# A change to a kernel

A Trainium2 kernel in raw Bass. Each change is traced through the code before it is run; then its result is given, and at the end why.

## The inputs

From the reference program:

~~~python
kernel_name = 'mk_gnn_resnorm_d2_gnn_r32_1728c5'
~~~

The reference program's inputs, by name, type and shape:

~~~text
x: float32 [3125, 64]
src: int32 [103125]
dst: int32 [103125]
edge_attr_32: float32 [103125, 32]
L0_gnn_u: float32 [16, 1]
L0_gnn_W1: float32 [97, 128]
L0_gnn_b1: float32 [128]
L0_gnn_W2: float32 [128, 64]
L0_gnn_b2: float32 [64]
L1_gnn_W_emb: float32 [32, 64]
L1_gnn_b_emb: float32 [64]
L1_gnn_Wl: float32 [3, 64, 64]
L1_gnn_bl: float32 [3, 64]
L1_gnn_Wr: float32 [3, 64, 64]
L1_gnn_br: float32 [3, 64]
L1_gnn_We: float32 [3, 64, 64]
L1_gnn_att: float32 [3, 64]
L1_gnn_bias: float32 [3, 64]
~~~

## The kernel

This version passes the check below. Parts that the changes do not touch are left out, as marked.

~~~python
from contextlib import ExitStack
import concourse.bass as bass
import concourse.mybir as mybir
F32, BF16, I32, U32 = mybir.dt.float32, mybir.dt.bfloat16, mybir.dt.int32, mybir.dt.uint32
ALU, ACT, AX = mybir.AluOpType, mybir.ActivationFunctionType, mybir.AxisListType
ENG = mybir.EngineType
P = 128
NODES, EDGES = 3125, 103125
EC, C, HID, LAYERS = 32, 64, 128, 3
G = 24
NG = 34
T = G * NG
ROWS = T * P
NT = 25
NPAD = NT * P
ACCW = NPAD + P
LO = 64
HI = NPAD // LO
HL = HI + LO
RW = EC + 1
QUARTERS = 4
STEPS = T // QUARTERS // 4
QROWS = ROWS // QUARTERS
BAT = 8
SC = C + 2
# ... lines 26 to 34 left out
def alone(eng, k):
    eng.sem_inc(k.passed, 1)
# ... lines 37 to 43 left out
def setup(nc, k, d):
    with ExitStack() as c:
        def sb(name, shape, dt=F32):
            return c.enter_context(nc.sbuf_tensor(name, shape, dt))
        def sem(name):
            return c.enter_context(nc.semaphore(name))
# ... lines 50 to 62 left out
        last_ps = [c.enter_context(nc.psum_tensor(f"last_ps{h}", [P, 512], F32)) for h in range(2)]
        wc_ps = c.enter_context(nc.psum_tensor("wc_ps", [P, 512], F32))
        wx_ps = c.enter_context(nc.psum_tensor("wx_ps", [P, 512], F32))
        block = c.enter_context(nc.Block())
        @block.sync
        def _(sp):
# ... lines 69 to 94 left out
        def _(pool):
# ... lines 96 to 120 left out
        def _(dve):
# ... lines 122 to 163 left out
        def _(pe):
            pe.wait_ge(dstf_ready, 1)
            pe.wait_ge(const_ready, 9)
            for h in range(2):
                half = slice(h * T // 2, (h + 1) * T // 2)
                pe.matmul(base_ps[h][:, 0:T // 2], k.ones[0:1, 0:P], dst_f[0:1, half], start=True, stop=True)
                mm = pe.matmul(last_ps[h][:, 0:T // 2], k.ones[0:1, 0:P], last_f[:, half], start=True, stop=True)
            mm.then_inc(base_ready, 1)
            pe.wait_ge(weights_in, 16 * 19)
            pe.matmul(wc_ps[:, 0:LAYERS * C], emb4[:], we[:].rearrange("p l n -> p (l n)"), start=True, stop=True)
            pe.matmul(wx_ps[0:C + 1, 0:LAYERS * C], embx[:], we[:].rearrange("p l n -> p (l n)"),
                      start=True, stop=True).then_inc(wc_ready, 1)
# ... lines 176 to 178 left out
def histogram(nc, k, d):
    with ExitStack() as c:
        def sb(name, shape, dt=F32):
            return c.enter_context(nc.sbuf_tensor(name, shape, dt))
        def sem(name):
            return c.enter_context(nc.semaphore(name))
# ... lines 185 to 190 left out
        cps = c.enter_context(nc.psum_tensor("counts_ps", [P, 512], F32))
        ops = c.enter_context(nc.psum_tensor("offset_ps", [P, 512], F32))
        block = c.enter_context(nc.Block())
        @block.vector
        def _(dve):
            step = chain(dve, dve_step)
            dve.tensor_copy(values[:, 0:HI, :], b3(k.iota_b[:, 0:HI], G))
            step(dve.tensor_copy(values[:, HI:HL, :], b3(k.iota_b[:], G)))
            with dve.Fori(0, NG // 2) as i:
                for u in range(2):
                    t = bass.ds((2 * i + u) * G, G)
                    dve.wait_ge(oh_used, 2 * i + u + 1)
                    dve.tensor_tensor(oh[u][:, 0:HI, :], values[:, 0:HI, :], rep(k.hi[:, t], HI), ALU.is_equal)
                    dve.tensor_tensor(oh[u][:, HI:HL, :], values[:, HI:HL, :], rep(k.lo[:, t], LO), ALU.is_equal)\
                        .then_inc(oh_ready, 1)
            dve.wait_ge(counted, 1)
            step(dve.tensor_copy(counts[:], cps[0:HI, 0:LO]))
            dve.tensor_tensor_scan(upto[:], k.ones[0:HI, 0:LO], counts[:], 0.0, ALU.mult, ALU.add).then_inc(upto_ready, 1)
            dve.wait_ge(upto_ready, 1)
            dve.wait_ge(off_ready, 1)
            step(dve.tensor_tensor(upto[:], upto[:], counts[:], ALU.subtract))
            dve.tensor_scalar(k.count_ring[0][:, 0, :], upto[:], ops[0:HI, 0:1], None, ALU.add).then_inc(table_ready, 1)
            dve.wait_ge(turned, 1)
            dve.tensor_copy(k.start_n[:], ops[:, 64:64 + NT])
            dve.tensor_copy(k.count_n[:], ops[:, 128:128 + NT])
        @block.tensor
        def _(pe):
            pe.matmul(cps[0:HI, 0:LO], k.sum_rows[0:1, SC - 1:SC].to_broadcast([1, HI]),
                      k.ones[0:1, 0:LO], start=True, stop=False, skip_group_check=True)
            pe.sem_inc(oh_used, 2)
            with pe.Fori(0, NG // 2) as i:
                for u in range(2):
                    pe.wait_ge(oh_ready, 2 * i + u + 1)
                    for j in range(G):
                        mm = pe.matmul(cps[0:HI, 0:LO], oh[u][:, 0:HI, j], oh[u][:, HI:HL, j],
                                       start=False, stop=False, skip_group_check=True)
                    mm.then_inc(oh_used, 1)
            pe.wait_ge(oh_used, NG + 2)
            pe.matmul(cps[0:HI, 0:LO], k.sum_rows[0:1, SC - 1:SC].to_broadcast([1, HI]),
                      k.ones[0:1, 0:LO], start=False, stop=True, skip_group_check=True).then_inc(counted, 1)
            pe.wait_ge(upto_ready, 1)
            pe.matmul(ops[0:HI, 0:1], k.upper[:], upto[:, LO - 1:LO], start=True, stop=True).then_inc(off_ready, 1)
            pe.wait_ge(table_in, 32)
            pe.wait_ge(table_ready, 1)
            pe.transpose(ops[:, 64:64 + NT], rows_of[:, 0, :], k.ident[0:NT, 0:NT])
            pe.transpose(ops[:, 128:128 + NT], rows_of[:, 1, :], k.ident[0:NT, 0:NT]).then_inc(turned, 1)
        @block.sync
        def _(sp):
            sp.wait_ge(table_ready, 1)
            sp.dma_start(d.tables[0].rearrange("(h l) -> h l", l=LO), k.count_ring[0][:, 0, :]).then_inc(table_out, 16)
            sp.dma_start(d.tables[1].rearrange("(h l) -> h l", l=LO), counts[:]).then_inc(table_out, 16)
            sp.wait_ge(table_out, 32)
            for m in range(2):
                sp.dma_start(rows_of[:, m, :], d.tables[m].rearrange("(i p) -> i p", p=P)).then_inc(table_in, 16)
def sort(nc, k, d):
    with ExitStack() as c:
# ... lines 247 to 250 left out
        def sem(name):
            return c.enter_context(nc.semaphore(name))
# ... lines 253 to 257 left out
        rank, before = sb("rank", [P, BAT]), sb("before", [P, BAT])
# ... lines 259 to 268 left out
        block = c.enter_context(nc.Block())
        B3 = G // BAT
        @block.sync
        def _(sp):
            with sp.Fori(0, NG // 2) as i:
                for u in range(2):
                    g = 2 * i + u
                    sp.wait_ge(rows_free, g + 1)
                    sp.dma_start(rows[u][:, :, 0:EC], d.attr[:, bass.ds(g * G, G), :]).then_inc(rows_in[u], 16)
        @block.gpsimd
        def _(pool):
            pool.sem_inc(rows_free, 2)
            def both(i, first):
                for u in range(2):
# ... lines 283 to 287 left out
                    for j in range(G):
                        if at_once and j % BAT == 0:
                            pool.wait_ge(place_ready, j // BAT + 1)
                        if j == BAT and not (first and u == 0):
                            pool.wait_ge(scattered[1 - u], 16 * G * (i + u))
                            pool.sem_inc(rows_free, 1)
# ... lines 294 to 299 left out
            pool.wait_ge(scattered[1], 16 * G * (NG // 2))
        @block.vector
        def _(dve):
            dve.tensor_copy(ident_b[:], k.ident[:]).then_inc(ident_ready, 1)
            with dve.Fori(0, NG // 2) as i:
                for u in range(2):
# ... lines 306 to 308 left out
                    dve.scalar_tensor_tensor(rows[u][:, :, EC], k.hi[:, bass.ds(g * G, G)], float(LO),
                                             k.lo[:, bass.ds(g * G, G)], ALU.mult, ALU.add).then_inc(src_ready, 1)
                    for q in range(B3):
                        b = B3 * g + q
                        dve.wait_ge(delta_ready, b + 1)
                        for j in range(BAT):
# ... lines 315 to 317 left out
                            if j:
                                dve.wait_ge(ring_ready, BAT * b + j)
# ... lines 320 to 330 left out
                        dve.tensor_tensor(picked[:], lp[:].rearrange("p (j n) -> p j n", n=LO),
                                          oh[u][:, q * BAT:(q + 1) * BAT, HI:HL], ALU.mult).then_inc(picked_ready, 1)
# ... lines 333 to 339 left out
        def _(act):
            act.sem_inc(found, 1)
            with act.Fori(0, NG * B3) as b:
                act.wait_ge(hi_turned, b + 1)
                act.wait_ge(found, b + 1)
                act.activation(hi_t[:], hp[0:HI, :].rearrange("p (j n) -> p j n", n=P), ACT.Copy).then_inc(hi_ready, 1)
        @block.tensor
        def _(pe):
            pe.wait_ge(ident_ready, 1)
            pe.sem_inc(source_used, 2)
            with pe.Fori(0, NG // 2) as i:
                for u in range(2):
# ... lines 352 to 355 left out
                    for q in range(B3):
                        b = B3 * g + q
                        for j in range(BAT):
                            mm = pe.transpose(hp[0:HI, j * P:(j + 1) * P], oh[u][:, q * BAT + j, 0:HI], ident_b[:])
                        mm.then_inc(hi_turned, 1)
                        for j in range(BAT):
                            mm = pe.matmul(dp[0:HI, j * LO:(j + 1) * LO], oh[u][:, q * BAT + j, 0:HI],
                                           oh[u][:, q * BAT + j, HI:HL], start=True, stop=True, skip_group_check=True)
                        mm.then_inc(delta_ready, 1)
                        for j in range(BAT):
                            if j % 4 == 0:
                                pe.wait_ge(source_used, 2 * b + j // 4 + 1)
                            mm = pe.matmul(bp[j // 4][:, (j % 4) * P:(j % 4 + 1) * P],
                                           rows[u][:, q * BAT + j, EC:EC + 1].to_broadcast([P, P]), k.ident[:],
                                           start=True, stop=True, skip_group_check=True)
                            if j % 4 == 3:
                                mm.then_inc(source_ready, 1)
                        pe.wait_ge(hi_ready, b + 1)
                        pe.wait_ge(ring_ready, BAT * (b + 1))
                        for j in range(BAT):
                            mm = pe.matmul(lp[:, j * LO:(j + 1) * LO], hi_t[:, j, :], k.count_ring[u][:, q * BAT + j, :],
                                           start=True, stop=True, skip_group_check=True)
                        mm.then_inc(found, 1)
def scan(nc, k, d):
    R = 3
    W = 4 * P
    with ExitStack() as c:
# ... lines 383 to 386 left out
        def sem(name):
            return c.enter_context(nc.semaphore(name))
# ... lines 389 to 407 left out
        block = c.enter_context(nc.Block())
        def in_steps(eng, step, peel=0):
            def at_step(i, q):
                def of(q, n):
# ... lines 412 to 424 left out
        def _(sp):
            with sp.Fori(0, LOOPS) as i:
                for r in range(R):
                    n = R * i + r
                    sp.wait_ge(attr_copied, n + 1)
                    sp.wait_ge(src_turned, n + 1)
                    sp.dma_start(rin[r][:, None], src_v[:, bass.ds(n, 1)]).then_inc(loaded[r], 16)
        @block.gpsimd
        def _(pool):
            pool.sem_inc(attr_copied, R)
            with pool.Fori(0, LOOPS) as i:
                for r in range(R):
                    pool.wait_ge(attr_turned, R * i + r + 1)
                    pool.wait_ge(loaded[r], 16 * (i + 1))
                    alone(pool, k)
                    pool.tensor_copy(attr[r][:].rearrange("p k (g c) -> p g k c", c=EC),
                                     rin[r][:].rearrange("p g (k c) -> p g k c", c=RW)[:, :, :, 0:EC])\
                        .then_inc(attr_copied, 1)
        @block.tensor
        def _(pe):
            pe.sem_inc(src_turned, R)
            pe.sem_inc(attr_turned, R)
            pe.sem_inc(flags_spread, R)
            pe.sem_inc(back_ready, R)
            def step(a, b, c):
                if a:
# ... lines 451 to 453 left out
                    for q in range(4):
                        mm = pe.transpose(srow_ps[0:QUARTERS, q:W:4], rin[r][:, :, q * RW + EC], k.ident[:])
                    mm.then_inc(src_turned, 1)
                if b:
# ... lines 458 to 463 left out
                    for q in range(4):
                        mm = pe.transpose(attr_ps[r][:, q:W:4], attr[r][:, q, :], k.ident[:])
                    mm.then_inc(attr_turned, 1)
                if c:
# ... lines 468 to 472 left out
                    for q in range(4):
                        mm = pe.transpose(sback[:, q * P:(q + 1) * P], sm[r][:, q:W:4], k.ident[:])
                    mm.then_inc(back_ready, 1)
# ... lines 476 to 478 left out
        def _(act):
            act.sem_inc(src_copied, 1)
            act.sem_inc(back_copied, 1)
            act.sem_inc(bar_ready, 1)
            act.wait_ge(init, 1)
            def step(a, b, c):
                if a:
# ... lines 486 to 490 left out
                    act.activation(src_row[r][:, 1:W + 1], srow_ps[0:QUARTERS, :], ACT.Copy).then_inc(src_copied, 1)
                if b:
# ... lines 493 to 496 left out
                    act.activation(bar[:], flags_ps[:], ACT.Copy, bias=-BIG, scale=BIG).then_inc(bar_ready, 1)
                if c:
# ... lines 499 to 504 left out
                    act.activation(rout[r][:, :, :, EC:2 * EC].rearrange("p g k c -> p k g c"),
                                   sback[:].rearrange("p (k g c) -> p k g c", k=4, c=EC), ACT.Copy).then_inc(back_copied, 1)
# ... lines 507 to 513 left out
        def _(dve):
# ... lines 515 to 519 left out
            dve.sem_inc(scanned, R)
            dve.sem_inc(flags_made, R)
# ... lines 522 to 549 left out
def nodes(nc, k, d):
    NF = 3 * EC + 2
    CH = [range(4 * c, min(4 * c + 4, NT)) for c in range((NT + 3) // 4)]
    with ExitStack() as c:
# ... lines 554 to 557 left out
        def sem(name):
            return c.enter_context(nc.semaphore(name))
# ... lines 560 to 562 left out
        cross, bar, some, per = sb("cross", [P, NT]), sb("bar_n", [P, NT]), sb("some", [P, NT]), sb("per", [P, NT])
# ... lines 564 to 577 left out
        block = c.enter_context(nc.Block())
        @block.sync
        def _(sp):
            for g in range(QUARTERS - 1):
                row = (g + 1) * QROWS - 1
                sp.dma_start(seam[:, g, :], d.runs[row, :].partition_broadcast(P)).then_inc(seam_in, 16)
        @block.gpsimd
        def _(pool):
            pool.wait_ge(at_ready, 1)
            for i in range(NT):
                pool.indirect_dma_start(run[:, i, :], None, d.runs,
                                        bass.IndirectOffsetOnAxis(at_i[:, i:i + 1].bitcast(U32), 0)).then_inc(gathered, 16)
        @block.vector
        def _(dve):
# ... lines 592 to 607 left out
            dve.wait_ge(gathered, 16 * NT)
# ... lines 609 to 617 left out
            dve.tensor_tensor(feat[:, :, 2 * EC:3 * EC], feat[:, :, 0:EC], b3(per[:], EC), ALU.mult).then_inc(feat_ready, 1)
# ... lines 619 to 622 left out
            dve.tensor_tensor(k.x[:], k.x[:], rep(k.b2[:], NT), ALU.add).then_inc(x_ready, 1)
# ... lines 624 to 629 left out
            dve.wait_ge(y_used, len(CH))
            norm(dve, step, k, z, k.x, mean, var, var_ready, std_ready, 1).then_inc(x_ready, 1)
        @block.scalar
        def _(act):
            def copy_features(n):
# ... lines 635 to 638 left out
                act.activation(ft[n % 2][:, 0:w], ft_ps[n % 2][0:NF, 0:w], ACT.Copy).then_inc(ft_ready, 1)
# ... lines 640 to 650 left out
            for n, tiles in enumerate(CH):
                w = len(tiles) * P
                act.wait_ge(x_turned, n + 1)
                act.activation(k.hT[0:C, tiles[0] * P:tiles[0] * P + w], t_ps[0:C, 0:w], ACT.Copy).then_inc(x_copied, 1)
        @block.tensor
        def _(pe):
            pe.wait_ge(feat_ready, 1)
            for i in range(NT):
                mm = pe.matmul(mean_ps[0:EC, 0:1], feat[:, i, 0:EC], k.ones[:, 0:1], start=(i == 0), stop=(i == NT - 1))
            mm.then_inc(sums_ready, 1)
            def turn_features(n):
                if n >= 2:
                    pe.wait_ge(ft_ready, n - 1)
                for j, i in enumerate(CH[n]):
                    mm = pe.transpose(ft_ps[n % 2][0:NF, j * P:(j + 1) * P], feat[:, i, :], k.ident[:])
                mm.then_inc(ft_turned, 1)
# ... lines 667 to 675 left out
            for n, tiles in enumerate(CH):
                w = len(tiles)
                if n + 2 < len(CH):
                    turn_features(n + 2)
                if n + 1 < len(CH):
# ... lines 681 to 684 left out
                for j in range(w):
                    mm = pe.matmul(y_ps[:, j * C:(j + 1) * C], h1[n % 2][:, j * P:(j + 1) * P], k.w2[:],
                                   start=True, stop=True, skip_group_check=True)
                mm.then_inc(y_done, 1)
# ... lines 689 to 691 left out
                              start=True, stop=True).then_inc(loop_ready, 1)
            pe.wait_ge(x_ready, 2)
            for n, tiles in enumerate(CH):
                if n:
                    pe.wait_ge(x_copied, n)
# ... lines 697 to 755 stand in the diff
    PART = [slice(0, 12), slice(12, NT)]
    with ExitStack() as c:
        def sb(name, shape, dt=F32):
            return c.enter_context(nc.sbuf_tensor(name, shape, dt))
        fp = [c.enter_context(nc.psum_tensor(f"fin_ps{b}", [P, 512], F32)) for b in range(2)]
        tp = [c.enter_context(nc.psum_tensor(f"hT_ps{b}", [P, 512], F32)) for b in range(4)]
        sums, el = sb("sums", [P, NT, SC]), sb("el", [P, NT, C])
        top = sb("top", [P, NT])
        w2, den = sb("w_pair", [P, 2, NT]), sb("den", [P, NT])
        block = c.enter_context(nc.Block())
        STEPS_F = 9
        @block.tensor
        def _(pe):
            for n, tiles in enumerate(CH):
                if n >= 2:
                    if n % 2:
                        pe.wait_ge(s.sums_copied_a, N // 2 * l + n // 2)
                    else:
                        pe.wait_ge(s.sums_copied, (N - N // 2) * l + n // 2)
                for j, i in enumerate(tiles):
                    mm = pe.transpose(fp[n % 2][:, j * SC:(j + 1) * SC], k.acc[0:SC, i * P:(i + 1) * P], k.ident[0:SC, 0:SC])
                mm.then_inc(s.sums_turned, 1)
            for n, tiles in enumerate(CH):
                if n in (0, 3):
                    pe.wait_ge(s.h_ready, 2 * l + n // 3 + 1)
                if n >= 4:
                    pe.wait_ge(s.h_copied, N * l + n - 3)
                if n in (0, 3) or n >= 4:
                    alone(pe, k)
                for j, i in enumerate(tiles):
                    mm = pe.transpose(tp[n % 4][0:C, j * P:(j + 1) * P], k.h[:, i, :], k.ident[:])
                mm.then_inc(s.h_turned, 1)
        @block.scalar
        def _(act):
            for n, tiles in enumerate(CH):
                if n % 2:
                    w = len(tiles)
                    act.wait_ge(s.sums_turned, N * l + n + 1)
                    act.activation(sums[:, tiles[0]:tiles[0] + w, :],
                                   fp[1][:, 0:w * SC].rearrange("p (i n) -> p i n", n=SC), ACT.Copy).then_inc(s.sums_copied_a, 1)
            act.wait_ge(s.pair_ready, l + 1)
            act.activation(w2[:], w2[:], ACT.Exp).then_inc(s.pair_exp, 1)
        @block.vector
        def _(dve):
            done = [0]
            def step(ins):
                done[0] += 1
                ins.then_inc(s.finish_step, 1)
                dve.wait_ge(s.finish_step, STEPS_F * l + done[0])
            for n, tiles in enumerate(CH):
                if n % 2 == 0:
                    w = len(tiles)
                    dve.wait_ge(s.sums_turned, N * l + n + 1)
                    dve.tensor_copy(sums[:, tiles[0]:tiles[0] + w, :],
                                    fp[0][:, 0:w * SC].rearrange("p (i n) -> p i n", n=SC)).then_inc(s.sums_copied, 1)
            dve.wait_ge(s.sums_copied, (N - N // 2) * (l + 1))
            dve.wait_ge(s.sums_copied_a, N // 2 * (l + 1))
# ... lines 813 to 821 left out
            for t in PART:
# ... lines 823 to 825 left out
                dve.sem_inc(s.h_ready, 1)
            for n, tiles in enumerate(CH):
                w = len(tiles) * P
                dve.wait_ge(s.h_turned, N * l + n + 1)
                dve.tensor_scalar(k.hT[0:C, tiles[0] * P:tiles[0] * P + w], tp[n % 4][0:C, 0:w], k.bias_c[:, 0:1],
                                  k.low[0:C, 0:1], ALU.add, ALU.max).then_inc(s.h_copied, 1)
            assert done[0] == STEPS_F
def output(nc, k, d):
    with ExitStack() as c:
# ... lines 835 to 837 left out
        block = c.enter_context(nc.Block())
        full = NODES // P
        @block.vector
        def _(dve):
            step = chain(dve, dve_step)
            step(dve.tensor_tensor(k.x[:], k.x[:], k.h[:], ALU.add))
            step(dve.tensor_tensor(k.x[:], k.x[:], rep(k.bias[:], NT), ALU.add))
            norm(dve, step, k, k.x, k.h, mean, var, var_ready, std_ready, 1).then_inc(z_ready, 1)
        @block.scalar
        def _(act):
            act.wait_ge(var_ready, 1)
            act.activation(var[:], var[:], ACT.Sqrt).then_inc(std_ready, 1)
        @block.sync
        def _(sp):
            sp.wait_ge(z_ready, 1)
            sp.dma_start(d.out[0:full * P, :].rearrange("(i p) n -> p i n", p=P), k.h[:, 0:full, :]).then_inc(out_done, 16)
            sp.dma_start(d.out[full * P:NODES, :], k.h[0:NODES - full * P, full, :]).then_inc(out_done, 16)
            sp.wait_ge(out_done, 32)
def edges(nc, k, d, s, l):
    R = 3
# ... lines 858 to 861 left out
    with ExitStack() as c:
        def sb(name, shape, dt=F32):
            return c.enter_context(nc.sbuf_tensor(name, shape, dt))
        def ps(name):
            return c.enter_context(nc.psum_tensor(name, [P, 512], F32))
# ... lines 867 to 869 left out
        idx = [sb(f"idx{r}", [P, G], I32) for r in range(R)]
# ... lines 871 to 884 left out
        e_ps = [ps(f"e_ps{b}") for b in range(2)]
        agg_ps = [ps(f"agg_ps{b}") for b in range(2)]
        s_ps, w_ps = ps("s_ps"), ps("w_ps")
        st = s_ps[0:G, 0:P]
        cin_ps = s_ps[0:G, P:P + 1]
        res_ps, tail_ps = s_ps[0:SC, 256:256 + G], s_ps[0:SC, 320:320 + G]
# ... lines 891 to 900 stand in the diff
            return l * SLOT[r] + i
        def in_order(eng, one, peel=0):
            one(0, 0)
            with eng.Fori(0, (NG - 1) // R - peel) as i:
                for q in range(1, R + 1):
                    one(*norm_i(i, q))
            for q in range(1, R * peel + 1):
                one(*norm_i((NG - 1) // R - peel, q))
        def in_steps(eng, step):
            def at_step(i, q):
                def of(q, g):
                    return norm_i(i, q) if 0 <= g < NG else None
                g = R * i + q if isinstance(i, int) else R
                step(of(q + 2, g + 2), of(q + 1, g + 1), of(q, g), of(q - 1, g - 1))
            full = (NG - 2 - 1) // R
            at_step(0, -1)
            at_step(0, 0)
            with eng.Fori(0, full) as i:
                for q in range(1, R + 1):
                    at_step(i, q)
            for g in range(R * full + 1, NG + 1):
# ... lines 922 to 931 stand in the diff
                        skip_runtime_bounds_check_because=WIN)
                    if h == 0:
                        sp.wait_ge(s.e_ready, N(i, r) * 3 + 3)
                        sp.dma_start(at[r][:], d.attrt[:, bass.ds(g * (G // 4 * P), G // 4 * P)]).then_inc(s.at_in[r], 16)
                        sp.wait_ge(s.weighted, N(i, r) + 1)
# ... lines 937 to 943 stand in the diff
                pool.wait_ge(s.weighted, N(i, r) + 1)
                pool.wait_ge(s.idx_in[r], (nth(i, r) + 1) * 16)
                alone(pool, k)
                for j in range(gathers(i, r)):
# ... lines 948 to 953 stand in the diff
            def one_hot(i, r):
                dve.wait_ge(s.agg_ready, N(i, r) * NB + 2)
                dve.tensor_tensor(m[r][:], rep(k.iota[:], G), b3(k.loc[:, bass.ds((i * R + r) * G, G)], P), ALU.is_equal)\
                    .then_inc(s.m_ready, 1)
            def loops():
                done = [0]
                def step(ins):
# ... lines 961 to 978 stand in the diff
                dve.scalar_tensor_tensor(e[:], e[:], NEG_SLOPE, e[:], ALU.mult, ALU.max).then_inc(s.e_step, 1)
                dve.wait_ge(s.e_step, n * 2 + 1)
                dve.tensor_tensor(e[:], e[:], rep(k.att[:], G), ALU.mult).then_inc(s.e_step, 1)
                dve.wait_ge(s.e_step, n * 2 + 2)
                dve.tensor_reduce(score[r][:], e[:], AX.X, ALU.add).then_inc(s.score_ready, 1)
            def weights(i, r):
                g, n = i * R + r, N(i, r)
                done = [0]
                def step(ins):
                    done[0] += 1
                    ins.then_inc(s.b_step, 1)
                    dve.wait_ge(s.b_step, n * 12 + done[0])
# ... lines 991 to 997 left out
                dve.tensor_copy(in_last[r][:], k.in_last[:, bass.ds(g * G, G)])
# ... lines 999 to 1002 left out
                step(dve.tensor_tensor_scan(crow[:, 1:G + 1], k.carry_b[:, bass.ds(g * G, G)], top_row, k.carry[:, 0:1],
                                            ALU.add, ALU.max))
                dve.tensor_tensor(cin_row[:], crow[:, 0:G], k.cont_b[:, bass.ds(g * G, G)], ALU.add).then_inc(s.cin_row_ready, 1)
# ... lines 1006 to 1018 left out
                dve.wait_ge(s.agg_ready, n * NB + 2)
# ... lines 1020 to 1022 left out
                dve.sem_inc(s.weighted, 1)
            def carry(i, r):
                g, n = i * R + r, N(i, r)
                done = [0]
                def step(ins):
                    done[0] += 1
                    ins.then_inc(s.c_step, 1)
                    dve.wait_ge(s.c_step, n * 3 + done[0])
                dve.wait_ge(s.tails_ready, n + 1)
                step(dve.tensor_tensor(keep[:], k.single[:, bass.ds(g * G, G)], res_ps, ALU.mult))
                step(dve.tensor_tensor_scan(k.partial[:, 1:G + 1], keep[:], tail_ps, k.partial[:, 0:1], ALU.mult, ALU.add))
                dve.wait_ge(s.agg_ready, n * NB + 14)
# ... lines 1035 to 1037 left out
            def step(mg, a, b, c):
# ... lines 1039 to 1045 left out
                    add(0, *a)
                    add(1, *a)
                if a:
                    add(2, *a)
                    scores(*a)
                if b:
# ... lines 1052 to 1057 stand in the diff
        def _(act):
# ... lines 1059 to 1065 stand in the diff
                        act.wait_ge(s.e_ready, n * 3 + q // 2 + 7)
# ... lines 1067 to 1074 stand in the diff
                        base[:] = nc.values_load_multi_w_load_instructions(
                            k.base_i[0:1, bass.ds(g * G + q * 4, HALF)], engines=[ENG.Activation], min_val=0,
                            max_val=NODES, skip_runtime_bounds_check_because=WIN)[1]
                    act.wait_ge(s.agg_ready, n * NB + q + 1 + 14)
                    for j in range(4):
                        act.wait_ge(s.window_done, n * G + 4 * q + j + 1)
                        alone(act, k)
                        act.activation(k.acc[0:SC, bass.ds(base[4 * (q % 3) + j], P)],
# ... lines 1083 to 1088 stand in the diff
                evacuate(2)
                if b:
                    act.wait_ge(s.dif_ready, N(*b) + 1)
                    act.activation(wt[:], dif[:], ACT.Exp).then_inc(s.weights_done, 1)
                evacuate(3)
                place(1)
                evacuate(4)
                place(2)
# ... lines 1097 to 1110 stand in the diff
                        pe.wait_ge(s.m_ready, n + 1)
                    pe.wait_ge(s.m_evacuated, n * NB + q + 1)
# ... lines 1113 to 1120 stand in the diff
                        pe.wait_ge(s.at_in[r], (nth(*a) + 1) * 16)
                        pe.wait_ge(s.xw_in[r], (nth(*a) + 1) * (16 * G))
                    pe.wait_ge(s.e_used, n * 3 + (2, 1, 3)[q])
                    pe.wait_ge(s.m_evacuated, n * NB + 2 * q + 4)
                    out = e_ps[q % 2]
                    for h in range(2):
                        t = (2 * q + h) * P
                        pe.matmul(out[:, h * 256:(h + 1) * 256], at[r][:, t:t + P], k.bd[:], start=(h == 0), stop=False,
                                  skip_group_check=True)
                    for j in range(BAT):
# ... lines 1131 to 1138 stand in the diff
                    out = agg_ps[q % 2]
                    for j in range(4):
                        pe.matmul(out[0:SC, j * P:(j + 1) * P], sw[r][:, 4 * q + j, :], m[r][:, 4 * q + j, :],
# ... lines 1142 to 1147 stand in the diff
                sum_up(1)
                turn(0)
                if b:
                    pe.wait_ge(s.score_ready, nb + 4)
                    pe.transpose(st, score[rb][:], k.ident[:]).then_inc(s.scores_turned, 1)
                turn(1)
                if b:
                    pe.wait_ge(s.run_ready, nb + 1)
                    alone(pe, k)
                    pe.transpose(top_row, run[:, P - 1:P], k.ident[0:G, 0:G]).then_inc(s.top_turned, 1)
                turn(2)
                if b:
                    pe.wait_ge(s.cin_row_ready, nb + 1)
                    alone(pe, k)
                    pe.matmul(cin_ps, cin_row[:], k.one[0:1, 0:1], start=True, stop=True, skip_group_check=True)\
# ... lines 1163 to 1166 left out
                if b:
                    pe.wait_ge(s.weights_done, nb + 1)
                    pe.wait_ge(s.b_step, nb * 12 + 10)
                    alone(pe, k)
# ... lines 1171 to 1180 left out
                if b:
                    pe.wait_ge(s.weighted, nb + 1 + 3)
                    for j in range(G):
                        mm = pe.matmul(tail_ps[:, j:j + 1], sw[rb][:, j, :],
                                       in_last[rb][:, j:j + 1], start=True, stop=True, skip_group_check=True)
                    mm.then_inc(s.tails_ready, 1)
# ... lines 1187 to 1189 left out
def build(nc, d):
    with ExitStack() as c:
# ... lines 1192 to 1194 left out
        def sem(name):
            return c.enter_context(nc.semaphore(name))
        k.src_i, k.base_i = sb("src_i", [P, T], I32), sb("base_i", [1, T], I32)
        k.x, k.h, k.xlr = sb("x", [P, NT, C]), sb("h", [P, NT, C]), sb("xlr", [P, NT, 2 * C])
        k.partial = sb("partial", [SC, G + 1])
        k.hT, k.acc = sb("hT", [C + 1, NPAD]), sb("acc", [P, ACCW])
# ... lines 1201 to 1204 left out
        k.loop_score, k.biast, k.bias_c = sb("loop_score", [P, NT]), sb("biast", [C, LAYERS]), sb("bias_c", [C, 1])
        k.carry, k.one, k.eq = sb("carry", [1, 1]), sb("one", [1, 1]), sb("eq", [G, P + 1])
        k.sum_rows, k.floor = sb("sum_rows", [G, SC]), sb("floor", [P, LAYERS])
        k.wlr_all, k.bd_all = sb("wlr_all", [C + 1, LAYERS, 2 * C]), sb("bd_all", [P, LAYERS, QUARTERS * C])
        k.att_all, k.bias_all, k.loop_all = (sb(n, [P, LAYERS, C]) for n in ("att_all", "bias_all", "loop_all"))
        k.wlr, k.bd = sb("wlr", [C + 1, 2 * C]), sb("bd", [P, QUARTERS * C])
        k.att, k.bias, k.loop, k.low = sb("att", [P, C]), sb("bias", [P, C]), sb("loop", [P, C]), sb("low", [P, 1])
        k.start_n, k.count_n = sb("start_n", [P, NT]), sb("count_n", [P, NT])
        k.wc = sb("wc", [EC, LAYERS * C])
        k.passed = sem("passed")
        with ExitStack() as early:
# ... lines 1216 to 1218 left out
            k.sq, k.spread = sb1("sq", [P, NT, C]), sb1("spread", [QUARTERS, P])
            with ExitStack() as sorting:
                def sb2(name, shape, dt=F32):
                    return sorting.enter_context(nc.sbuf_tensor(name, shape, dt))
                k.hi, k.lo = sb2("hi", [P, T], BF16), sb2("lo", [P, T], BF16)
                k.earlier, k.upper = sb2("earlier", [P, P]), sb2("upper", [HI, HI])
                k.count_ring = [sb2(f"count_ring{u}", [HI, G, LO]) for u in range(2)]
                setup(nc, k, d)
                histogram(nc, k, d)
                sort(nc, k, d)
# ... lines 1229 to 1235 stand in the diff
        s.scores_turned, s.run_ready, s.top_turned, s.cin_row_ready = sem("scores_turned"), sem("run_ready"), sem("top_turned"), sem("cin_row_ready")
# ... lines 1237 to 1242 stand in the diff
            [sem(f"{n}{r}") for r in range(3)] for n in ("at_in", "xw_in", "gathered", "ids_in", "idx_in"))
        with nc.Block() as block:
            @block.sync
            def _(sp):
                sp.sem_inc(s.m_evacuated, 2)
                sp.sem_inc(s.e_used, 2)
                sp.sem_inc(s.e_ready, 9)
                sp.sem_inc(s.weighted, 3)
                sp.sem_inc(s.score_ready, 3)
                sp.sem_inc(s.agg_evacuated, 2)
# ... lines 1253 to 1259 stand in the diff
        output(nc, k, d)
def kernel(**inputs):
    import numpy as np
    import concourse.bacc as bacc
    from concourse.bass_utils import run_bass_kernel_spmd
# ... lines 1265 to 1267 left out
    def tiles(v):
# ... lines 1269 to 1271 left out
    arrays = dict(
        src=tiles(a["src"]), dst=tiles(a["dst"]),
        dstg=dst.reshape(NG, G, P).transpose(1, 0, 2).reshape(G, NG * P),
        attr=attr.transpose(1, 0, 2),
        attrt=attr.reshape(T // 4, 4, P, EC).transpose(1, 3, 0, 2).reshape(P, T // 4 * P),
        x=np.pad(a["x"], ((0, NPAD - NODES), (0, 0))).reshape(NT, P, C).transpose(1, 0, 2),
        w1=a["L0_gnn_W1"], b1=a["L0_gnn_b1"], w2=a["L0_gnn_W2"], b2=a["L0_gnn_b2"], u=a["L0_gnn_u"],
        wembt=a["L1_gnn_W_emb"].T, bemb=a["L1_gnn_b_emb"].reshape(C, 1), wl=a["L1_gnn_Wl"], bl=a["L1_gnn_bl"],
        wr=a["L1_gnn_Wr"], br=a["L1_gnn_br"], we=a["L1_gnn_We"], att=a["L1_gnn_att"], bias=a["L1_gnn_bias"],
        biast=a["L1_gnn_bias"].T)
    arrays = {n: np.ascontiguousarray(v) for n, v in arrays.items()}
    def given(name):
        v = arrays[name]
        return nc.dram_tensor(f"in_{name}", v.shape, mybir.dt.from_np(v.dtype), kind="ExternalInput").ap()
    d = Named()
    d.src, d.dst, d.dstg, d.attr = given("src"), given("dst"), given("dstg"), given("attr")
# ... lines 1288 to 1290 left out
    d.br, d.we, d.att, d.bias = given("br"), given("we"), given("att"), given("bias")
    d.biast = given("biast")
# ... lines 1293 to 1296 left out
    d.xl_d, d.xr_d = nc.dram_tensor("xl_d", (NPAD, C), F32).ap(), nc.dram_tensor("xr_d", (NPAD + P, C), F32).ap()
# ... lines 1298 to 1300 left out
~~~

## The check

Each version is built for the chip and then run in the instruction-level simulator with its race detector on. The run must end, and the outputs must be finite and agree with the reference within bounds. A version can fail by a data race, a semaphore race, a deadlock, NaN or inf, wrong values, a read of memory that it has not written, or a refusal by the build. The simulator fills memory that was never written with NaN and refuses most reads of bytes that still belong to an earlier tile.

## Change 1, to the kernel above

~~~diff
--- before.py
+++ after.py
@@ -697,59 +697,6 @@
                 for j, i in enumerate(tiles):
                     mm = pe.transpose(t_ps[0:C, j * P:(j + 1) * P], k.x[:, i, :], k.ident[:])
                 mm.then_inc(x_turned, 1)
-def project(nc, k, d, s, l):
-    with ExitStack() as c:
-        pp = [c.enter_context(nc.psum_tensor(f"proj_ps{b}", [P, 512], F32)) for b in range(2)]
-        CH = [range(4 * n, min(4 * n + 4, NT)) for n in range((NT + 3) // 4)]
-        N = len(CH)
-        block = c.enter_context(nc.Block())
-        @block.scalar
-        def _(act):
-            act.activation(k.bd[:], k.bd_all[:, bass.ds(l, 1), :].rearrange("p a n -> p (a n)"), ACT.Copy)
-            for n, tiles in enumerate(CH):
-                if n % 2:
-                    w = len(tiles)
-                    act.wait_ge(s.projected, N * l + n + 1)
-                    act.activation(k.xlr[:, tiles[0]:tiles[0] + w, :],
-                                   pp[1][:, 0:w * P].rearrange("p (i n) -> p i n", n=2 * C), ACT.Copy).then_inc(s.rows_ready_a, 1)
-        @block.vector
-        def _(dve):
-            dve.tensor_copy(k.wlr[:], k.wlr_all[:, bass.ds(l, 1), :].rearrange("p a n -> p (a n)")).then_inc(s.weights_ready, 1)
-            for to, of in ((k.att, k.att_all), (k.bias, k.bias_all), (k.loop, k.loop_all)):
-                dve.tensor_copy(to[:], of[:, bass.ds(l, 1), :].rearrange("p a n -> p (a n)"))
-            dve.tensor_copy(k.low[:], k.floor[:, bass.ds(l, 1)])
-            dve.tensor_copy(k.bias_c[:], k.biast[:, bass.ds(l, 1)])
-            for n, tiles in enumerate(CH):
-                if n % 2 == 0:
-                    w = len(tiles)
-                    dve.wait_ge(s.projected, N * l + n + 1)
-                    dve.tensor_copy(k.xlr[:, tiles[0]:tiles[0] + w, :],
-                                    pp[0][:, 0:w * P].rearrange("p (i n) -> p i n", n=2 * C)).then_inc(s.rows_ready_v, 1)
-        @block.tensor
-        def _(pe):
-            pe.wait_ge(s.weights_ready, l + 1)
-            for n, tiles in enumerate(CH):
-                if n >= 2:
-                    if n % 2:
-                        pe.wait_ge(s.rows_ready_a, (N // 2) * l + n // 2)
-                    else:
-                        pe.wait_ge(s.rows_ready_v, (N - N // 2) * l + n // 2)
-                for j, i in enumerate(tiles):
-                    mm = pe.matmul(pp[n % 2][:, j * P:(j + 1) * P], k.hT[0:C + 1, i * P:(i + 1) * P], k.wlr[:],
-                                   start=True, stop=True, skip_group_check=True)
-                mm.then_inc(s.projected, 1)
-        @block.sync
-        def _(sp):
-            for n, tiles in enumerate(CH):
-                if n % 2:
-                    sp.wait_ge(s.rows_ready_a, (N // 2) * l + n // 2 + 1)
-                else:
-                    sp.wait_ge(s.rows_ready_v, (N - N // 2) * l + n // 2 + 1)
-                t = slice(tiles[0], tiles[-1] + 1)
-                for part, to in ((slice(0, C), d.xl_d), (slice(C, 2 * C), d.xr_d[0:NPAD, :])):
-                    sp.dma_start(to.rearrange("(i p) n -> p i n", p=P)[:, t, :], k.xlr[:, t, part]).then_inc(s.rows_out, 16)
-            sp.wait_ge(s.rows_out, 32 * N * (l + 1))
-            alone(sp, k)
 def finish(nc, k, d, s, l):
     CH = [range(4 * n, min(4 * n + 4, NT)) for n in range((NT + 3) // 4)]
     N = len(CH)
@@ -891,10 +838,27 @@
         top_row = w_ps[0:1, 0:G]
         wt_ps, sh_ps = w_ps[:, 32:32 + G], w_ps[:, 64:64 + G]
         block = c.enter_context(nc.Block())
+        CH = [range(t, min(t + 4, NT)) for t in range(0, NT, 4)]
+        N_CH = len(CH)
+        def copied(eng, n):
+            if n % 2:
+                eng.wait_ge(s.rows_ready_a, N_CH // 2 * l + n // 2 + 1)
+            else:
+                eng.wait_ge(s.rows_ready_v, (N_CH - N_CH // 2) * l + n // 2 + 1)
+        def rows_of_chunk(n):
+            tiles = CH[n]
+            return (k.xlr[:, tiles[0]:tiles[-1] + 1, :],
+                    e_ps[n % 2][:, 0:len(tiles) * P].rearrange("p (j n) -> p j n", n=2 * C))
         def norm_i(i, q):
             return i + q // R, q % R
         def gathers(i, r):
             return G - PAD if isinstance(i, int) and i * R + r == NG - 1 else G
+        def done_with(eng, of, q, tiles, *sems):
+            if skipped(of, q + 1, tiles) and not skipped(of, q, tiles):
+                for sem, per in sems:
+                    eng.sem_inc(sem, (G // tiles - 1 - q) * per)
+        def skipped(of, q, tiles):
+            return q < G // tiles and q * tiles >= gathers(*of)
         def N(i, r):
             return l * NG + i * R + r
         def nth(i, r):
@@ -922,10 +886,13 @@
                 at_step(full, g - R * full)
         @block.sync
         def _(sp):
+            def sources(i, r):
+                sp.wait_ge(s.score_ready, N(i, r) + 1)
+                sp.dma_start(idx[r][:], d.src[:, bass.ds((i * R + r) * G, G)]).then_inc(s.idx_in[r], 16)
             def load(i, r):
                 g = i * R + r
-                sp.wait_ge(s.score_ready, N(i, r) + 1)
-                sp.dma_start(idx[r][:], d.src[:, bass.ds(g * G, G)]).then_inc(s.idx_in[r], 16)
+                if not isinstance(i, int) or g + 1 < NG:
+                    sources(*norm_i(i, r + 1))
                 for h in range(2):
                     _, base = nc.values_load_multi_w_load_instructions(
                         k.base_i[0:1, bass.ds(g * G + h * HALF, HALF)], engines=[ENG.SP], min_val=0, max_val=NODES,
@@ -937,7 +904,17 @@
                         sp.dma_start(ids[r][:], d.dstg[:, bass.ds(g * P, P)]).then_inc(s.ids_in[r], 16)
                     for j in range(HALF):
                         sp.dma_start(xw[r][:, h * HALF + j, :], d.xr_d[bass.ds(base[j], P), :]).then_inc(s.xw_in[r], 16)
-            in_order(sp, load)
+            sources(0, 0)
+            for n, tiles in enumerate(CH):
+                copied(sp, n)
+                t = slice(tiles[0], tiles[-1] + 1)
+                sp.dma_start(d.xl_d.rearrange("(i p) n -> p i n", p=P)[:, t, :], k.xlr[:, t, 0:C]).then_inc(s.xl_out, 16)
+            for part in (slice(0, NT // 2), slice(NT // 2, NT)):
+                sp.dma_start(d.xr_d[0:NPAD, :].rearrange("(i p) n -> p i n", p=P)[:, part, :],
+                             k.xlr[:, part, C:2 * C]).then_inc(s.xr_out, 16)
+            sp.wait_ge(s.xr_out, 32 * (l + 1))
+            alone(sp, k)
+            in_order(sp, load, peel=1)
         @block.gpsimd
         def _(pool):
             def gather(i, r):
@@ -948,6 +925,8 @@
                     pool.indirect_dma_start(xg[r][:, j, :], None, d.xl_d,
                                             bass.IndirectOffsetOnAxis(idx[r][:, j:j + 1].bitcast(U32), 0))\
                         .then_inc(s.gathered[r], 16)
+            pool.wait_ge(s.xl_out, 16 * N_CH * (l + 1))
+            alone(pool, k)
             in_order(pool, gather, peel=1)
         @block.vector
         def _(dve):
@@ -961,18 +940,23 @@
                     done[0] += 1
                     ins.then_inc(s.loop_step, 1)
                     dve.wait_ge(s.loop_step, l * 5 + done[0])
+                copied(dve, N_CH - 2)
+                copied(dve, N_CH - 1)
                 step(dve.tensor_tensor(k.h[:], k.xlr[:, :, 0:C], k.xlr[:, :, C:2 * C], ALU.add))
                 step(dve.tensor_tensor(k.h[:], k.h[:], rep(k.loop[:], NT), ALU.add))
                 step(dve.scalar_tensor_tensor(k.h[:], k.h[:], NEG_SLOPE, k.h[:], ALU.mult, ALU.max))
                 step(dve.tensor_tensor(k.h[:], k.h[:], rep(k.att[:], NT), ALU.mult))
                 step(dve.tensor_reduce(k.loop_score[:], k.h[:], AX.X, ALU.add))
             def add(q, i, r):
+                if skipped((i, r), q, BAT):
+                    return
                 if q == 0:
                     of_slot = SLOT[r] * G - (PAD if r == (NG - 1) % R else 0)
                     dve.wait_ge(s.gathered[r], l * (16 * of_slot) + i * (16 * G) + 16 * gathers(i, r))
                 dve.wait_ge(s.e_ready, N(i, r) * 3 + q + 1 + 9)
                 dve.tensor_tensor(e[:, q * BAT:(q + 1) * BAT, :], e_ps[q % 2][:].rearrange("p (j n) -> p j n", n=C),
                                   xg[r][:, q * BAT:(q + 1) * BAT, :], ALU.add).then_inc(s.e_used, 1)
+                done_with(dve, (i, r), q, BAT, (s.e_used, 1))
             def scores(i, r):
                 n = N(i, r)
                 dve.wait_ge(s.e_used, n * 3 + 3 + 2)
@@ -1052,6 +1036,14 @@
                     carry(*b)
                 if mg and b:
                     one_hot(*mg)
+            dve.tensor_copy(k.wlr[:], k.wlr_all[:, bass.ds(l, 1), :].rearrange("p a n -> p (a n)")).then_inc(s.weights_ready, 1)
+            for to, of in ((k.att, k.att_all), (k.bias, k.bias_all), (k.loop, k.loop_all), (k.bd, k.bd_all)):
+                dve.tensor_copy(to[:], of[:, bass.ds(l, 1), :].rearrange("p a n -> p (a n)"))
+            dve.tensor_copy(k.low[:], k.floor[:, bass.ds(l, 1)])
+            dve.tensor_copy(k.bias_c[:], k.biast[:, bass.ds(l, 1)])
+            for n in range(0, N_CH, 2):
+                dve.wait_ge(s.projected, N_CH * l + n + 1)
+                dve.tensor_copy(*rows_of_chunk(n)).then_inc(s.rows_ready_v, 1)
             in_steps(dve, step)
             alone(dve, k)
         @block.scalar
@@ -1059,7 +1051,7 @@
             base = []
             def step(mg, a, b, c):
                 def evacuate(q):
-                    if not a:
+                    if not a or skipped(a, q, 4):
                         return
                     n = N(*a)
                     if q % 2 == 0:
@@ -1067,8 +1059,9 @@
                     act.wait_ge(s.m_turned, n * NB + q + 1)
                     act.activation(mt[:, 4 * q:4 * q + 4, :], m_ps[q % 2][:].rearrange("p (j n) -> p j n", n=P), ACT.Copy)\
                         .then_inc(s.m_evacuated, 1)
+                    done_with(act, a, q, 4, (s.m_evacuated, 1))
                 def place(q):
-                    if not c:
+                    if not c or skipped(c, q, 4):
                         return
                     n, g = N(*c), c[0] * R + c[1]
                     if q % 3 == 0:
@@ -1083,6 +1076,7 @@
                                        agg_ps[q % 2][0:SC, j * P:(j + 1) * P], ACT.Copy).then_inc(s.window_done, 1)
                     act.wait_ge(s.window_done, n * G + 4 * q + 5)
                     act.sem_inc(s.agg_evacuated, 1)
+                    done_with(act, c, q, 4, (s.agg_evacuated, 1), (s.window_done, 4))
                 place(0)
                 evacuate(0)
                 evacuate(1)
@@ -1097,14 +1091,26 @@
                 evacuate(5)
                 for q in range(3, NB):
                     place(q)
+            for n in range(1, N_CH, 2):
+                act.wait_ge(s.projected, N_CH * l + n + 1)
+                to, of = rows_of_chunk(n)
+                act.activation(to, of, ACT.Copy).then_inc(s.rows_ready_a, 1)
             in_steps(act, step)
         @block.tensor
         def _(pe):
+            pe.wait_ge(s.weights_ready, l + 1)
+            for n, tiles in enumerate(CH):
+                if n >= 2:
+                    copied(pe, n - 2)
+                for j, i in enumerate(tiles):
+                    mm = pe.matmul(e_ps[n % 2][:, j * P:(j + 1) * P], k.hT[0:C + 1, i * P:(i + 1) * P], k.wlr[:],
+                                   start=True, stop=True, skip_group_check=True)
+                mm.then_inc(s.projected, 1)
             def step(mg, a, b, c):
                 if b:
                     nb, rb = N(*b), b[1]
                 def turn(q):
-                    if not a:
+                    if not a or skipped(a, q, 4):
                         return
                     n, r = N(*a), a[1]
                     if q == 0:
@@ -1113,8 +1119,9 @@
                     for j in range(4):
                         mm = pe.transpose(m_ps[q % 2][:, j * P:(j + 1) * P], m[r][:, 4 * q + j, :], k.ident[:])
                     mm.then_inc(s.m_turned, 1)
+                    done_with(pe, a, q, 4, (s.m_turned, 1))
                 def add_up(q):
-                    if not a:
+                    if not a or skipped(a, q, BAT):
                         return
                     n, r = N(*a), a[1]
                     if q == 0:
@@ -1131,8 +1138,9 @@
                         mm = pe.matmul(out[:, j * C:(j + 1) * C], mt[:, q * BAT + j, :], xw[r][:, q * BAT + j, :],
                                        start=False, stop=(j == BAT - 1), skip_group_check=True)
                     mm.then_inc(s.e_ready, 1)
+                    done_with(pe, a, q, BAT, (s.e_ready, 1))
                 def sum_up(q):
-                    if not c:
+                    if not c or skipped(c, q, 4):
                         return
                     n, r = N(*c), c[1]
                     pe.wait_ge(s.agg_evacuated, n * NB + q + 1)
@@ -1142,6 +1150,7 @@
                                   start=(j == 0), stop=False, skip_group_check=True)
                     pe.matmul(out[0:SC, 0:512:P], k.ident[0:SC, 0:SC], carried[:, 4 * q:4 * q + 4], start=False, stop=True,
                               skip_group_check=True).then_inc(s.agg_ready, 1)
+                    done_with(pe, c, q, 4, (s.agg_ready, 1))
                 if c:
                     pe.wait_ge(s.carried_ready, N(*c) + 1)
                 sum_up(0)
@@ -1229,7 +1238,7 @@
             scan(nc, k, d)
             nodes(nc, k, d)
         s.weights_ready, s.projected, s.rows_ready_a, s.rows_ready_v = sem("weights_ready"), sem("projected"), sem("rows_ready_a"), sem("rows_ready_v")
-        s.rows_out, s.sums_turned, s.sums_copied, s.h_ready = sem("rows_out"), sem("sums_turned"), sem("sums_copied"), sem("h_ready")
+        s.xl_out, s.sums_turned, s.sums_copied, s.h_ready = sem("xl_out"), sem("sums_turned"), sem("sums_copied"), sem("h_ready")
         s.h_turned, s.h_copied, s.pair_ready, s.pair_exp = sem("h_turned"), sem("h_copied"), sem("pair_ready"), sem("pair_exp")
         s.finish_step, s.m_ready, s.m_turned, s.m_evacuated = sem("finish_step"), sem("m_ready"), sem("m_turned"), sem("m_evacuated")
         s.e_ready, s.e_used, s.e_step, s.score_ready = sem("e_ready"), sem("e_used"), sem("e_step"), sem("score_ready")
@@ -1237,6 +1246,7 @@
         s.cin_turned, s.dif_ready, s.weights_done, s.weights_turned = sem("cin_turned"), sem("dif_ready"), sem("weights_done"), sem("weights_turned")
         s.scale_ready, s.weighted, s.b_step = sem("scale_ready"), sem("weighted"), sem("b_step")
         s.agg_ready, s.agg_evacuated, s.window_done = sem("agg_ready"), sem("agg_evacuated"), sem("window_done")
+        s.xr_out = sem("xr_out")
         s.loop_step, s.sums_copied_a = sem("loop_step"), sem("sums_copied_a")
         s.tails_ready, s.carried_ready, s.c_step, s.first_id = sem("tails_ready"), sem("carried_ready"), sem("c_step"), sem("first_id")
         s.at_in, s.xw_in, s.gathered, s.ids_in, s.idx_in = (
@@ -1253,7 +1263,6 @@
                 sp.sem_inc(s.agg_ready, 14)
                 sp.sem_inc(s.window_done, 1)
         with nc.Fori(0, LAYERS) as l:
-            project(nc, k, d, s, l)
             edges(nc, k, d, s, l)
             finish(nc, k, d, s, l)
         k.sq = c.enter_context(nc.sbuf_tensor("sq_o", [P, NT, C], F32))
~~~

### Trace

1. The hunks in order.
 - `project` goes, with its two PSUM tensors and its block.
 - `edges` gains `CH`, `copied`, `rows_of_chunk` (banks `e_ps[0]`, `e_ps[1]`), `done_with` and `skipped`.
 - The sync queue gets `sources`, one group ahead; the xl and xr stores on `xl_out` and `xr_out`; and `peel=1`.
 - Pool waits for `xl_out`.
 - The vector engine waits `copied` before `loops`, skips in `add`, and takes over the weight copies (now with `k.bd`) and the even chunks.
 - The scalar engine skips in `evacuate` and `place` and copies the odd chunks.
 - TensorE projects into `e_ps` and skips in `turn`, `add_up` and `sum_up`.
 - `rows_out` becomes `xl_out`; `xr_out` is added; the call of `project` is dropped.

2. Chunk arithmetic. NT = 25, so `CH` has 7 chunks, the last of one tile. The even chunks 0, 2, 4, 6 give 4 increments of `rows_ready_v` a layer; the odd ones 1, 3, 5 give 3 of `rows_ready_a`. `copied(5)` waits for 3l+3 and `copied(6)` for 4l+4, the layer ends. `projected` gives 7 a layer, matching `N_CH * l + n + 1`. A full chunk is 4·128 fp32 = 512 columns, one bank.

3. Can the projection overwrite a bank still being read? For n = 2, TensorE waits `copied(pe, 0)`; for n = 6, `copied(pe, 4)`. Chunks 5 and 6 have no direct wait before `add_up` reuses the banks. But `add_up` waits for `xw_in`, and the sync queue starts those loads only after `copied(sp, n)` for all seven chunks and `sp.wait_ge(s.xr_out, 32 * (l + 1))`. That chain orders both copies before the reuse.

4. Who writes `k.bd` before `add_up` reads it? `weights_ready` comes from the `wlr` copy, before the `k.bd` copy, so it does not cover it. The load chain does: `copied(sp, 6)` needs the vector engine's chunk-6 copy, later on that strict FIFO, and `xw_in` follows it. In `loops`, `copied(dve, N_CH - 1)` waits on the vector engine's own last chunk copy, after the copies to `k.loop` and `k.att`. Where the step calls `loops` is left out.

5. DRAM order. The xl stores raise `xl_out` by 7·16 a layer, and Pool waits `16 * N_CH * (l + 1)`, the full total. The two xr stores give 32 and the sync queue waits for 32(l+1). Both waits require all the layer's increments, which is the completion rule of the Trainium skill's DMA page.

6. Does reading `idx` ahead deadlock or overwrite? `sources` for group g+1 waits `score_ready >= N+2`. With the initial 3 this needs groups up to g-2 scored, and g-2 is the previous user of slot (g+1)%3. Its score follows its gather, so the old indices are finished with. Nothing in scoring g-2 needs load g. With `peel=1` the loop runs i = 0..9, up to g = 30; the integers then give 31, 32, 33, and `g + 1 < NG` stops sources for 34.

7. Which batches are skipped? T is 816 tiles; 103125 edges fill 805 tiles and part of one more. Group 33 begins at tile 792, so 14 of its tiles hold edges. The line defining `PAD` is left out; the arithmetic and its use in `gathers` suggest 10. Then `skipped` with 4 tiles is true for q = 4 and 5 (16 and 20 >= 14), and with BAT it is true for q = 2. `in_steps` has full = 10, so group 33 reaches every stage as the integer (11, 0). Symbolic groups get 24 and skip nothing.

8. Do the totals stay right? By 4: at q = 3, `(6 - 1 - 3) * 1` = 2 is added, so 4 + 2 = 6. By BAT: at q = 1, 1 is added, so 2 + 1 = 3. `window_done` takes 16 + 2·4 = 24. The next layer's bases hold, so no missing count causes a deadlock.

9. Stale values: `e[:, 16:24]` keeps group 32's finite product, and those scores belong to padding at the end. `sum_up` no longer uses tiles 16 to 23, and tile 14 still places a window beyond the last node. No NaN source is visible in the printed lines; the lines of `weights` that are left out cannot be checked.

10. When do the compensating increments fire? In `turn(3)` TensorE executes `mm.then_inc(s.m_turned, 1)` and at once `done_with(pe, a, q, 4, (s.m_turned, 1))`, which is `eng.sem_inc(sem, 2)` with no wait between. The Trainium skill's PSUM page says a sequencer-only increment after an engine instruction waits only for dispatch; it can land while the matmul is in flight. The passing code treats `sem_inc` that way in `place`: it waits `window_done` to `n * G + 4 * q + 5` before `act.sem_inc(s.agg_evacuated, 1)`.

11. Can such an early increment satisfy a real wait? Let n be group 33's `N`. After `turn(2)` `m_turned` is 6n+3. `evacuate(3)` waits for 6n+4. The transposes of `turn(3)` would make it 6n+4, but the loose +2 alone makes it 6n+5. The scalar engine may then read `m_ps[1]` while TensorE still writes it. The wait that meant the transpose can be met by another increment.

12. The other places.
 - `evacuate(3)` puts a loose +2 on `m_evacuated`. With the initial 2, three evacuations give 6n+5, and `add_up(1)` waits for 6n+6; 6n+7 can come before `mt[:, 12:16]` is written.
 - `add_up(1)` puts a loose +1 on `e_ready`. The base is 9, after q = 0 the value is 3n+10, and `add(1)` waits for 3n+11, so the loose increment suffices.
 - `sum_up(3)` has the same shape: 6n+17 before its last matmul, +2 gives 6n+19, and `place(3)` waits for 6n+18.
 - `add(1)` closes: `scores` waits `n * 3 + 3 + 2`, which needs both real additions as well as the loose one.
 - `place(3)` closes, because its completion wait stands before `done_with`.

13. Does any other wait cover step 11? Before the scalar engine's activation for q = 3, the printed waits are the `m_turned` one and, by queue order, earlier work; for `evacuate(3)` these include `dif_ready` of group 32. None names completion of the last transpose. Nothing closes the suspicion.

14. Weighing. The move of the projection, the stores and the skip totals hold. The loose increments fail on `m_turned`, `m_evacuated`, `e_ready` and `agg_ready`, all in the first layer's group 33. Each wait can be met by a sequencer increment instead of the completion it stands for, and a data race on the bank or on `mt` follows from it. The forecast is a semaphore race, reported first at the tail of layer 0; the remaining doubt is whether the detector orders `sem_inc` behind the preceding engine instruction.

Verdict before the run: it fails with a semaphore race (chance of passing: 30 in 100).

### Result

The version failed with a semaphore race.

~~~text
SemaphoreRace: PE (I-9095) increments semaphore 192:m_turned from 202 to 204 and is not ordered after Activation (I-7157)'s wait for it >= 201, which can be met by PE (I-9084) (incremented it to 201) and also by this update: on hardware the wait may pass after either.
~~~

## Trying a fix

Steps 10 and 11 found it: `done_with` after `turn(3)` is the loose 202-to-204 update. The message names `evacuate(2)`'s wait for 201, one earlier than step 11's. Each compensation needs its predecessors complete, so the shared `done_with` should wait, covering step 12's places too.

~~~diff
--- before.py
+++ after.py
@@ -856,5 +856,6 @@
         def done_with(eng, of, q, tiles, *sems):
             if skipped(of, q + 1, tiles) and not skipped(of, q, tiles):
-                for sem, per in sems:
+                for sem, per, first in sems:
+                    eng.wait_ge(sem, N(*of) * (G // tiles * per) + (q + 1) * per + first)
                     eng.sem_inc(sem, (G // tiles - 1 - q) * per)
         def skipped(of, q, tiles):
@@ -957,5 +958,5 @@
                 dve.tensor_tensor(e[:, q * BAT:(q + 1) * BAT, :], e_ps[q % 2][:].rearrange("p (j n) -> p j n", n=C),
                                   xg[r][:, q * BAT:(q + 1) * BAT, :], ALU.add).then_inc(s.e_used, 1)
-                done_with(dve, (i, r), q, BAT, (s.e_used, 1))
+                done_with(dve, (i, r), q, BAT, (s.e_used, 1, 2))
             def scores(i, r):
                 n = N(i, r)
@@ -1060,5 +1061,5 @@
                     act.activation(mt[:, 4 * q:4 * q + 4, :], m_ps[q % 2][:].rearrange("p (j n) -> p j n", n=P), ACT.Copy)\
                         .then_inc(s.m_evacuated, 1)
-                    done_with(act, a, q, 4, (s.m_evacuated, 1))
+                    done_with(act, a, q, 4, (s.m_evacuated, 1, 2))
                 def place(q):
                     if not c or skipped(c, q, 4):
@@ -1077,5 +1078,5 @@
                     act.wait_ge(s.window_done, n * G + 4 * q + 5)
                     act.sem_inc(s.agg_evacuated, 1)
-                    done_with(act, c, q, 4, (s.agg_evacuated, 1), (s.window_done, 4))
+                    done_with(act, c, q, 4, (s.agg_evacuated, 1, 2), (s.window_done, 4, 1))
                 place(0)
                 evacuate(0)
@@ -1120,5 +1121,5 @@
                         mm = pe.transpose(m_ps[q % 2][:, j * P:(j + 1) * P], m[r][:, 4 * q + j, :], k.ident[:])
                     mm.then_inc(s.m_turned, 1)
-                    done_with(pe, a, q, 4, (s.m_turned, 1))
+                    done_with(pe, a, q, 4, (s.m_turned, 1, 0))
                 def add_up(q):
                     if not a or skipped(a, q, BAT):
@@ -1139,5 +1140,5 @@
                                        start=False, stop=(j == BAT - 1), skip_group_check=True)
                     mm.then_inc(s.e_ready, 1)
-                    done_with(pe, a, q, BAT, (s.e_ready, 1))
+                    done_with(pe, a, q, BAT, (s.e_ready, 1, 9))
                 def sum_up(q):
                     if not c or skipped(c, q, 4):
@@ -1151,5 +1152,5 @@
                     pe.matmul(out[0:SC, 0:512:P], k.ident[0:SC, 0:SC], carried[:, 4 * q:4 * q + 4], start=False, stop=True,
                               skip_group_check=True).then_inc(s.agg_ready, 1)
-                    done_with(pe, c, q, 4, (s.agg_ready, 1))
+                    done_with(pe, c, q, 4, (s.agg_ready, 1, 14))
                 if c:
                     pe.wait_ge(s.carried_ready, N(*c) + 1)
~~~

For `m_turned` the new wait is for 202, so the addition comes after the increments that the waits for 201 and 202 count. The initial values 0, 2, 9, 2, 14, 2 and 1 give the exact count already due at every call, and the issuing engine itself produces it, so no deadlock should arise. Totals stay the same. A wrong offset, or a fault in later layers or left-out lines that the first stop hid, is the remaining risk; passing is likely. Chance of passing: 84 in 100.

The patched version passed the check.

The run confirms that the patched version passes; it was not run on a chip. The patch cures the fault: each bare addition now follows completion of the real increments before it. TensorE now waits out `turn(3)`, `add_up(1)` and `sum_up(3)` before going on, and the scalar engine waits out `evacuate(3)`. "Each compensation needs its predecessors complete" is too wide: `scores` waits for the full `e_used`, which needs both real additions as well as the bare one. In `place` the new `window_done` wait asks for the same count as the wait already there, so it adds nothing. No run tested the six calls of `done_with`, which cover seven semaphores, one by one.

## Why change 1 failed

An increment that a wait did not count is safe when it is ordered after the wait, or after the increments that the wait counted. The loose +2 was ordered after neither. By the Trainium skill's PSUM page a sequencer-only increment waits only for dispatch, so it does not follow the completion of `turn(2)`'s transposes. The `m_evacuated` wait in `turn(3)`, for 202 with 2 given at the start, needs only `evacuate(0)` and `evacuate(1)` of group 33, so it does not follow the wait of `evacuate(2)` either. Before the change `m_turned` rose only with the completion of the transposes.

A chip could be harmed: the scalar engine could read an `m_ps` bank while transposes are still in flight, giving stale data or a PSUM collision (not run).

The trace in hindsight. The forecast was right, and its cause was the real one. Steps 10 and 11 decided it and hold. Step 11 tested `evacuate(3)`'s wait; the wait of `evacuate(2)` was the one reported.

Step 7 guessed `PAD`; the printed +2 fits it but only fixes q = 3 as the last batch. Step 9 rested partly on left-out lines; the patched version keeps the same skips and its outputs were finite, which bears it out.

Step 14's doubt about the detector is settled: it does not order the bare increment behind the completion of the preceding transposes. The siblings of step 12 are not named by the message. In the patched version each of their additions first waits for the exact count that the real increments give, so the pass does not show whether each alone would have been reported.

To carry over. When skipped work is made up by bare semaphore increments, check each wait that they could meet: unless the wait needs all the real increments as well as the bare one, the bare increment must be ordered after that wait, on whichever engine it stands, or after the real increments that the wait counts. A bare increment behind the producer's own matmul or transpose can meet a wait early.
